# A change to a kernel

A Trainium2 kernel in Tile. Each change is traced through the code before it is run; then its result is given, and at the end why.

## The inputs

From the reference program:

~~~python
kernel_name = 'mk_adj_resnorm_d2_adj_512_b98d68'
def setup_inputs(seed: int = 0):
    np.random.seed(seed)
    _w = jnp.asarray
    def _rec_inputs():
        import jax
        import jax.numpy as jnp
        _gk = jax.random.key(seed)
        x = -0.0002928 + 1 * jax.random.normal(jax.random.fold_in(_gk, 1), (32, 512, 512), jnp.float32)
        _a = jax.random.bernoulli(jax.random.fold_in(_gk, 2), 0.0625, (512, 512))
        _a = jnp.logical_or(_a, jnp.swapaxes(_a, -1, -2))
        _a = jnp.logical_or(_a, jnp.eye(512, dtype=bool))
        _af = _a.astype(jnp.float32)
        adj = _af
        return x, adj
    x, adj = _rec_inputs()
    def _L0_gnn_setup():
        import jax, jax.numpy as jnp
        import numpy as np
        B, N, D = (4, 2048, 512)
        H, HD = (8, 64)
        key = jax.random.key(seed)
        ks = jax.random.split(key, 6)
        x = jax.random.normal(ks[0], (B, N, D), dtype=jnp.float32)
        adj = (jax.random.uniform(ks[1], (N, N)) < 0.1).astype(jnp.float32)
        adj = jnp.maximum(adj, jnp.eye(N, dtype=jnp.float32))
        s = 0.02
        Wq = jax.random.normal(ks[2], (D, H * HD), dtype=jnp.float32) * s
        Wk = jax.random.normal(ks[3], (D, H * HD), dtype=jnp.float32) * s
        Wv = jax.random.normal(ks[4], (D, H * HD), dtype=jnp.float32) * s
        bq = jnp.zeros((H * HD,), dtype=jnp.float32)
        bk = jnp.zeros((H * HD,), dtype=jnp.float32)
        bv = jnp.zeros((H * HD,), dtype=jnp.float32)
        return {'x': x, 'adj': adj, 'Wq': Wq, 'bq': bq, 'Wk': Wk, 'bk': bk, 'Wv': Wv, 'bv': bv}
    _L0_gnn_all = _L0_gnn_setup()
    _L0_gnn_in = {k: v for k, v in _L0_gnn_all.items() if k in ('Wq', 'bq', 'Wk', 'bk', 'Wv', 'bv', )}
    del _L0_gnn_all
    def _L1_gnn_setup():
        import jax, jax.numpy as jnp
        import numpy as np
        B, N, D, O = (8, 4096, 512, 512)
        key = jax.random.key(seed)
        k1, k2, k3, k4 = jax.random.split(key, 4)
        x = jax.random.normal(k1, (B, N, D), dtype=jnp.float32)
        adj = jax.random.uniform(k2, (N, N), dtype=jnp.float32)
        weight = jax.random.normal(k3, (D, O), dtype=jnp.float32) * 0.02
        bias = jax.random.normal(k4, (O,), dtype=jnp.float32) * 0.02
        return {'x': x, 'adj': adj, 'weight': weight, 'bias': bias}
    _L1_gnn_all = _L1_gnn_setup()
    _L1_gnn_in = {k: v for k, v in _L1_gnn_all.items() if k in ('weight', 'bias', )}
    del _L1_gnn_all
    return {
        "x": x,
        "adj": adj,
        "L0_gnn_Wq": _L0_gnn_in["Wq"],
        "L0_gnn_bq": _L0_gnn_in["bq"],
        "L0_gnn_Wk": _L0_gnn_in["Wk"],
        "L0_gnn_bk": _L0_gnn_in["bk"],
        "L0_gnn_Wv": _L0_gnn_in["Wv"],
        "L0_gnn_bv": _L0_gnn_in["bv"],
        "L1_gnn_weight": _L1_gnn_in["weight"],
        "L1_gnn_bias": _L1_gnn_in["bias"],
    }
~~~

## The kernel

This version passes the check below. Parts that the changes do not touch are left out, as marked.

~~~python
from contextlib import ExitStack
import concourse.bass as bass
import concourse.tile as tile
from concourse import mybir
from concourse.masks import make_identity
from concourse._compat import with_exitstack
FP = mybir.dt.float32
FR = mybir.dt.float32r
I32 = mybir.dt.int32
U8 = mybir.dt.uint8
AF = mybir.ActivationFunctionType
ALU = mybir.AluOpType
AX = mybir.AxisListType
EPS = 1e-5
# ... lines 15 to 25 stand in the diff
BOUND = 1.0e20
def load_row(nc, pool, v, name):
    t = pool.tile([P, v.shape[0]], FP, name=name)
    nc.sync.dma_start(t, bass.AP(tensor=v.tensor, offset=v.offset, ap=[[0, P], [1, v.shape[0]]]))
    return t
def load_col(nc, pool, v, name):
    t = pool.tile([P, v.shape[0] // P], FP, name=name)
    nc.sync.dma_start(t, v.rearrange("(c p) -> p c", p=P))
    return t
def load_weight(pool, w, name, queue):
    t = pool.tile([P, w.shape[0] // P, w.shape[1]], FP, name=name)
# ... lines 37 to 39 left out
def general_kernel(ctx: ExitStack, tc, x, adj, Wq, bq, Wk, bk, Wv, bv, W1, b1, out):
    nc = tc.nc
    B, N, D = x.shape
    H = Wq.shape[1] // HD
    NB, DB = N // P, D // P
    root = float(HD) ** 0.5
    consts = ctx.enter_context(tc.tile_pool(name="g_consts", bufs=1))
    work = ctx.enter_context(tc.tile_pool(name="g_work", bufs=1))
    psum = ctx.enter_context(tc.tile_pool(name="g_psum", bufs=1, space=bass.MemoryType.PSUM))
    ident = consts.tile([P, P], FP, name="g_ident")
# ... lines 50 to 52 left out
    wq = load_weight(consts, Wq, "g_wq", nc.scalar)
    wk = load_weight(consts, Wk, "g_wk", nc.sync)
    wv = load_weight(consts, Wv, "g_wv", nc.scalar)
    w1 = load_weight(consts, W1, "g_w1", nc.scalar)
    bq_c = load_col(nc, consts, bq, "g_bq")
    bk_c = load_col(nc, consts, bk, "g_bk")
    bv_r = load_row(nc, consts, bv, "g_bv")
    b1_r = load_row(nc, consts, b1, "g_b1")
    adj_s = consts.tile([P, NB, N], FP, name="g_adj")
# ... lines 62 to 64 left out
    def transpose(dst, src):
        for c in range(NB):
            pt = psum.tile([P, NB, P], FP, name="g_pt")
            for m in range(NB):
                nc.tensor.transpose(pt[:, m, :], src[:, c, m * P:(m + 1) * P], ident)
            nc.vector.tensor_copy(dst[:, :, c * P:(c + 1) * P], pt)
    def product(dst, left, right, bias=None, col=None):
# ... lines 72 to 94 left out
    adjT = consts.tile([P, NB, N], FP, name="g_adjT")
    transpose(adjT, adj_s)
    with tc.For_i(0, B, 1) as b:
# ... lines 98 to 104 left out
        product(q, wq, flip, col=bq_c)
        product(k, wk, flip, col=bk_c)
        product(v, flip, wv, bias=bv_r)
# ... lines 108 to 139 left out
        product(z, y, w1)
        nc.vector.tensor_add(rows, rows, z)
        norm(rows)
        nc.sync.dma_start(out[bass.ds(b, 1)].rearrange("o (c p) d -> p (o c) d", p=P), rows)
def gnn_resnorm_kernel(tc, *args):
    nc = tc.nc
    with tc.tile_pool(name="verdict", bufs=1) as keep:
        verdict = keep.tile([1, 1], I32, name="verdict")
        fast_kernel(tc, verdict, *args)
        amiss = nc.values_load(verdict[0:1, 0:1], min_val=0, max_val=1,
# ... lines 150 to 155 stand in the diff
    B, N, D = x.shape
    H = Wq.shape[1] // HD
# ... lines 158 to 164 stand in the diff
    psum = ctx.enter_context(tc.tile_pool(name="psum", bufs=1, space=bass.MemoryType.PSUM))
    passing = ctx.enter_context(tc.tile_pool(name="passing", bufs=2, space=bass.MemoryType.DRAM))
# ... lines 167 to 181 stand in the diff
            place_squares(IN[b, d], x[b], d)
    def place_squares(t, rows, d):
# ... lines 184 to 209 stand in the diff
    nc.gpsimd.memset(ones, 1.0)
    eps = consts.tile([P, 1], FP, name="eps")
    nc.gpsimd.memset(eps, EPS)
    zero = consts.tile([P, 1], FP, name="zero")
    nc.gpsimd.memset(zero, 0.0)
    watched = consts.tile([P, 2, NB, GROUP], FP, name="watched")
    nc.gpsimd.memset(watched, 0.0)
    adjT = consts.tile([P, NB, N], FR, name="adjT")
    inexact = consts.tile([P, NB], FP, name="inexact")
    gap = consts.tile([P, NB, N], U8, name="gap")
    def adjacency(c):
        turned = work.tile([P, N], FP, name="attT")
        nc.vector.transpose(turned, adj_s[:, c, :, :].rearrange("p j f -> p (j f)"))
# ... lines 223 to 319 stand in the diff
            RSTD[b + which] = work.tile([P, 2 * NB], FP, name="rstd", bufs=3)
            SHIFT[b + which] = work.tile([P, 2 * NB], FP, name="shift", bufs=3)
        st = work.tile([P, nc.vector.BN_STATS_DIM], FP, name="bnst")
        nc.vector.bn_stats(st, X[b][:, c, :])
        nc.vector.bn_aggr(STAT[b + which][:, which * NB + c, :], st)
    def square_root(t, slots):
        nc.scalar.activation(RSTD[t][:, slots], STAT[t][:, slots, 1], AF.Sqrt, bias=eps)
    def invert_root(t, slots):
        rstd = RSTD[t][:, slots]
        nc.vector.reciprocal(rstd, rstd)
        nc.vector.scalar_tensor_tensor(SHIFT[t][:, slots], STAT[t][:, slots, 0], -1.0, rstd,
                                       op0=ALU.mult, op1=ALU.mult)
    def normalise(t, slot):
# ... lines 333 to 433 stand in the diff
        later = []
        for hp in range(g * PAIRS, (g + 1) * PAIRS):
            for j in range(NB):
                e = E[b, hp, j] = work.tile([P, 2, N], FP, name="e", bufs=8)
# ... lines 438 to 444 stand in the diff
                                                   op0=ALU.mult, op1=ALU.add)
                nc.scalar.activation(e, e, AF.Exp, scale=1.0 / root)
            added = [(add_exponentials, b, hp, j) for j in range(1, NB)]
            if hp % PAIRS:
                later = added
            else:
                run(added)
        return later
    def add_exponentials(b, hp, j):
        if j == 1:
            ES[b, hp] = work.tile([P, 2, N], FP, name="es", bufs=PAIRS)
        nc.gpsimd.tensor_add(ES[b, hp], ES[b, hp] if j > 1 else E[b, hp, 0], E[b, hp, j])
    def attend(b, hp):
        po = bank(N)
# ... lines 459 to 471 stand in the diff
        at = AT[b, hp] = work.tile([P, N], FP, name="attT")
        if (b, hp // PAIRS) == (B - 1, HP // PAIRS - 1):
            nc.scalar.activation(at, po, AF.Copy)
            return
        nc.vector.transpose(at, po)
        TURNED[b, hp] = passing.tile([P, N], FP, name="turned")
        nc.sync.dma_start(TURNED[b, hp], at)
    def fetch_rows(b, hp):
        rows = ROWS[b, hp] = work.tile([P, NB, P], FP, name="rows")
        turned = TURNED.pop((b, hp)).rearrange("(i r) (c j f) -> j r c i f", r=SQ, c=NB, f=SQ)
        for j in range(P // SQ):
            nc.sync.dma_start(rows[j * SQ:(j + 1) * SQ, :, :].rearrange("p c (i f) -> p c i f", f=SQ), turned[j])
    def fold_squares(b, hp):
# ... lines 485 to 498 stand in the diff
            nc.sync.dma_start(PASSED[b, hp // PAIRS], part.rearrange("p i c h -> p i (c h)"))
    def fetch_parts(b, g):
        part = PART[b, g].rearrange("p a c h -> p a (c h)")
        passed = PASSED.pop((b, g)).rearrange("(a r) i x -> i r a x", r=SQ)
        for i in range(P // SQ):
            nc.sync.dma_start(part[i * SQ:(i + 1) * SQ, :, :], passed[i])
    def add_up(b, g):
        both = work.tile([P, 2, NB, GROUP], FP, name="inverse")
        total, inverse = both[:, 0, :, :], both[:, 1, :, :]
        nc.vector.tensor_reduce(total, PART.pop((b, g)).rearrange("p a c h -> p c h a"), axis=AX.X, op=ALU.add)
        nc.vector.reciprocal(inverse, total)
        nc.gpsimd.tensor_add(watched, watched, both)
        INVERSE[b, g] = inverse
    def inverse_of(b, hp):
        first = 2 * hp % GROUP
# ... lines 514 to 521 left out
        cols = X[b][:, :, hp * P:(hp + 1) * P]
        nc.gpsimd.tensor_add(cols, cols, ROWS.pop((b, hp)))
    def last_residual(b, hp):
        pt = bank(NB, 2, HD)
# ... lines 526 to 528 left out
        cols = X[b][:, :, hp * P:(hp + 1) * P]
        nc.vector.tensor_add(cols, pt.rearrange("p c s d -> p c (s d)"), cols)
    def judge():
        seen = consts.tile([P, 3], FP, name="seen")
        nc.vector.tensor_reduce(seen[:, 0:2], watched.rearrange("p k c h -> p k (c h)"), axis=AX.X, op=ALU.add)
        nc.vector.tensor_reduce(seen[:, 2:3], inexact, axis=AX.X, op=ALU.add)
        well = consts.tile([P, 4], FP, name="well")
        nc.vector.tensor_scalar(well[:, 0:2], seen[:, 0:2], BOUND, None, op0=ALU.is_le)
        nc.vector.tensor_scalar(well[:, 2:3], seen[:, 2:3], 0.0, None, op0=ALU.is_equal)
        nc.vector.tensor_reduce(well[:, 3:4], well[:, 0:3], axis=AX.X, op=ALU.min)
        return well[:, 3:4]
    def run(units):
        for unit in units:
            unit[0](*unit[1:])
    still = work.tile([P, N], FP, name="attT")[:, 0:P]
    nc.vector.memset(still, 0.0)
# ... lines 545 to 597 stand in the diff
        lo, hi = which * NB, (which + 1) * NB
        return [(square_root, t, slice(lo, hi)), (invert_root, t, slice(lo, hi))] + [
# ... lines 600 to 607 stand in the diff
        merged = []
# ... lines 609 to 756 stand in the diff
    import numpy as np
    import concourse.bacc as bacc
    from concourse.bass_utils import run_bass_kernel_spmd
    nc = bacc.Bacc("TRN2", target_bir_lowering=False, num_devices=1)
    arrays, args = {}, []
    for name in _INS:
        a = np.ascontiguousarray(inputs[name])
        arrays[f"in_{name}_dram"] = a
        args.append(nc.dram_tensor(f"in_{name}_dram", a.shape, mybir.dt.from_np(a.dtype), kind="ExternalInput").ap())
    shape = arrays["in_x_dram"].shape
# ... lines 767 to 771 left out
~~~

## The check

Each version is built for the chip and then run in the instruction-level simulator with its race detector on. The run must end, and the outputs must be finite and agree with the reference within bounds. A version can fail by a data race, a semaphore race, a deadlock, NaN or inf, wrong values, a read of memory that it has not written, or a refusal by the build. The simulator fills memory that was never written with NaN and refuses most reads of bytes that still belong to an earlier tile. Tile gives a tile its slot at its first write; tiles of one tag take their slots in the order in which the code first writes them, while other ready work may be reordered; a deadlock over slots is found when the kernel is built.

## Change 1, to the kernel above

~~~diff
--- before.py
+++ after.py
@@ -15,11 +15,8 @@
 NEG = -1.0e9
 P = 128
 HD = 64
-FACTORS = {1: ("A11", "B11"), 2: ("A12", "B21"), 3: ("S4", "B22"), 4: ("A22", "T4"),
-           5: ("S1", "T1"), 6: ("S2", "T2"), 7: ("S3", "T3")}
-ORDER = (1, 5, 6, 7, 2, 3, 4)
-A_AT = {"A11": 0, "A12": 1, "A21": 2, "S3": 2, "A22": 3, "S1": 4, "S2": 5, "S4": 6}
-B_AT = {"B11": 0, "B21": 1, "B12": 2, "T3": 2, "B22": 3, "T1": 4, "T2": 5, "T4": 6}
+EPSILON = 2.0 ** -12
+SHRINK = 1.0 - 2.0 ** -13
 SQ = 32
 XIN = 4
 GROUP = 4
@@ -150,6 +147,7 @@
                                skip_runtime_bounds_check_because="it is a comparison's result, 0 or 1")
         with tc.If(amiss > 0):
             general_kernel(tc, *args)
+HIGH, REST, BOTH = 0, 1, 2
 @with_exitstack
 def fast_kernel(ctx: ExitStack, tc, verdict, x, adj, Wq, bq, Wk, bk, Wv, bv, W1, b1, out):
     nc = tc.nc
@@ -158,7 +156,7 @@
     HP = H // 2
     NB = N // P
     DB = D // P
-    assert N == 512 and D == 512 and H * HD == D and B > 2
+    assert N == 512 and D == 512 and H * HD == D and B > 3
     root = float(HD) ** 0.5
     consts = ctx.enter_context(tc.tile_pool(name="consts", bufs=1))
     work = ctx.enter_context(tc.tile_pool(name="work", bufs=2))
@@ -167,15 +165,19 @@
     ctx.enter_context(tc.manual_schedule())
     def bank(*shape):
         return psum.tile([P, *shape], FP, name="bank", tag="bank", bufs=8)
+    def plain(t):
+        return t.bitcast(FP)
     X, IN = {}, {}
-    half = N // 2
+    def rows_tile(b):
+        if b == B - 1:
+            return work.tile([P, NB, D], FP, name="xlast", tag="wv", bufs=1)
+        return work.tile([P, NB, D], FP, name="xs", bufs=2)
     def load(b):
-        X[b] = work.tile([P, NB, D], FP, name="xT" if b == B - 1 > 1 else "xs", bufs=1 if b == B - 1 > 1 else 2)
+        X[b] = rows_tile(b)
         nc.sync.dma_start(X[b], x[b].rearrange("(c p) d -> p c d", p=P))
-    def load_block(b, c, cols=slice(0, D)):
-        if (b, c) not in IN:
-            IN[b, c] = work.tile([P, D], FP, name="xin", bufs=XIN)
-        nc.sync.dma_start(IN[b, c][:, cols], x[b, c * P:(c + 1) * P, cols])
+    def load_block(b, c):
+        IN[b, c] = work.tile([P, D], FP, name="xin", bufs=XIN)
+        nc.sync.dma_start(IN[b, c], x[b, c * P:(c + 1) * P, :])
     def load_squares(b):
         for d in range(DB):
             IN[b, d] = work.tile([P, N // SQ, SQ], FP, name="xin", bufs=XIN)
@@ -184,26 +186,26 @@
         for i in range(P // SQ):
             cols = rows[:, d * P + i * SQ:d * P + (i + 1) * SQ]
             nc.sync.dma_start(t[i * SQ:(i + 1) * SQ, :, :], cols.rearrange("(j r) f -> r j f", r=SQ))
-    def load_factors(w, name, t=None):
-        if t is None:
-            t = consts.tile([P, 7, 2, half], FP, name=name)
-        for s in range(2):
-            nc.sync.dma_start(t[:, 2 * s:2 * s + 2, :, :].rearrange("p a c f -> p (a c) f"),
-                              w[:, s * half:(s + 1) * half].rearrange("(c p) f -> p c f", p=P))
-        return t
-    wq = consts.tile([P, 7, 2, half], FP, name="wq")
-    def load_factor(name, r, c):
-        nc.sync.dma_start(wq[:, B_AT[name], :, :], Wq[r * half:(r + 1) * half, c * half:(c + 1) * half].rearrange(
-            "(c p) f -> p c f", p=P))
-    for c in range(2):
-        load_block(0, c, slice(0, half))
-    load_factor("B11", 0, 0)
-    for c in range(2):
-        load_block(0, c, slice(half, D))
-    for c in (2, 3):
+    RAW = {}
+    def load_raw(which, w, m):
+        if m % 2 == 0:
+            RAW[which, m // 2] = work.tile([P, 2, DB, P], FP, name="e", bufs=8)
+        nc.sync.dma_start(RAW[which, m // 2][:, m % 2, :, :],
+                          w[:, m * P:(m + 1) * P].rearrange("(c p) f -> p c f", p=P))
+    def load_halves(which, w, name, bufs):
+        for i in range(2):
+            RAW[which, i] = work.tile([P, 2, D], FP, name=name, bufs=bufs)
+            nc.sync.dma_start(RAW[which, i], w[2 * i * P:2 * (i + 1) * P, :].rearrange("(c p) f -> p c f", p=P))
+    load_block(0, 0)
+    load_raw("q", Wq, 0)
+    for c in range(1, NB):
         load_block(0, c)
-    for name, r, c in (("B21", 1, 0), ("B12", 0, 1), ("B22", 1, 1)):
-        load_factor(name, r, c)
+    load_raw("k", Wk, 0)
+    bq_c = load_col(nc, consts, bq, "bq_c")
+    bk_c = load_col(nc, consts, bk, "bk_c")
+    for m in range(1, DB):
+        load_raw("q", Wq, m)
+        load_raw("k", Wk, m)
     ident = consts.tile([P, P], FP, name="ident")
     make_identity(nc, ident)
     ones = consts.tile([P, 1], FP, name="ones")
@@ -223,97 +225,102 @@
         nc.scalar.activation(adjT[:, c, :], turned, AF.Copy)
         nc.vector.tensor_scalar(gap[:, c, :], turned, 0.0, None, op0=ALU.is_equal)
     def look_for_low_half(c):
-        kept = work.tile([P, N], FR, name="high")
+        kept = work.tile([P, N], FR, name="kept", tag="turn")
         squares = adj_s[:, c, :, :].rearrange("p j f -> p (j f)")
         nc.scalar.activation(kept, squares, AF.Copy)
         cut = work.tile([P, N], FP, name="attT")
-        nc.vector.tensor_tensor(cut, squares, kept.bitcast(FP), op=ALU.not_equal)
+        nc.vector.tensor_tensor(cut, squares, plain(kept), op=ALU.not_equal)
         nc.vector.tensor_reduce(inexact[:, c:c + 1], cut, axis=AX.X, op=ALU.add)
     XT, QT, KT, V = {}, {}, {}, {}
-    def sum_weights(w, n):
-        b11, b21, b12, b22, t1, t2, t4 = (w[:, i, :, :] for i in range(7))
-        nc.vector.tensor_sub(*((t1, b12, b11), (b12, b22, b12), (t2, b22, t1), (t4, b21, t2))[n])
-    def combine(w, bias, which=range(4)):
-        for n in which:
-            sum_weights(w, n)
-        width = bias.shape[1] // 2
-        nc.vector.tensor_sub(bias[:, width:], bias[:, width:], bias[:, :width])
-    def combine_rows(t, engine=nc.gpsimd, which=range(3)):
-        a11, a12, a21, _, s1, s2, s4 = (t[:, i, :, :] for i in range(7))
-        for n in which:
-            engine.tensor_sub(*((s2, s1, a11), (a21, a11, a21), (s4, a12, s2))[n])
-    def x_transpose(b, c, sides=(0, 1)):
-        if b not in XT:
-            XT[b] = work.tile([P, 7, 2, half], FP, name="xT", bufs=1)
-        xt = XT[b]
-        pt = bank(2, 2, P)
-        for d in (2 * s + k for s in sides for k in range(2)):
-            nc.tensor.transpose(pt[:, d // 2, d % 2, :], IN[b, c][:, d * P:(d + 1) * P], ident)
-        below, cols, lo, hi = c // 2, slice(c % 2 * P, (c % 2 + 1) * P), sides[0], sides[-1] + 1
-        nc.scalar.activation(xt[:, 2 * below + lo:2 * below + hi, :, cols], pt[:, lo:hi, :, :], AF.Copy)
-        if below:
-            nc.vector.tensor_add(xt[:, A_AT["S1"], :, cols], pt[:, 1, :, :], xt[:, A_AT["A21"], :, cols])
+    def split_high(high, a):
+        nc.scalar.activation(high, a, AF.Copy, scale=EPSILON * SHRINK)
+    def split_rest(rest, high, a):
+        nc.vector.scalar_tensor_tensor(rest, plain(high), -1.0 / EPSILON, a, op0=ALU.mult, op1=ALU.add)
+    def split_both(both, high, rest, engine=nc.gpsimd):
+        engine.tensor_sub(both, plain(high), plain(rest))
+    def split_weight(high, rest, both, w, temp):
+        nc.scalar.activation(high, w, AF.Copy, scale=SHRINK / EPSILON)
+        nc.scalar.activation(temp, w, AF.Copy, scale=SHRINK)
+        nc.vector.scalar_tensor_tensor(rest, w, 1.0 / EPSILON, plain(high), op0=ALU.mult, op1=ALU.subtract)
+        nc.gpsimd.tensor_sub(both, plain(rest), plain(temp))
+    def factors(name="factors"):
+        return work.tile([P, 3, DB, N], FR, name=name, tag="factors", bufs=1)
+    def x_transpose(c):
+        if c == 0:
+            XT[0] = factors()
+        pt = bank(DB, P)
+        for d in range(DB):
+            nc.tensor.transpose(pt[:, d, :], IN[0, c][:, d * P:(d + 1) * P], ident)
+        high, rest, both = (XT[0][:, f, :, c * P:(c + 1) * P] for f in range(3))
+        split_high(high, pt)
+        split_rest(rest, high, pt)
+        split_both(both, high, rest)
+    TURN = {}
     def turn_squares(b, d):
+        TURN[b, d] = work.tile([P, N], FP, name="turn", bufs=2)
+        nc.vector.transpose(TURN[b, d], IN[b, d].rearrange("p j f -> p (j f)"))
+    def split_x(b, d):
         if d == 0:
-            XT[b] = work.tile([P, 7, 2, half], FP, name="xT", bufs=1)
-        xt = XT[b]
-        nc.vector.transpose(xt[:, d // 2:d // 2 + 3:2, d % 2, :],
-                            IN[b, d].rearrange("p j f -> p (j f)").rearrange("p (a n) -> p a n", a=2))
-    def sum_rows(b):
-        xt = XT[b]
-        nc.gpsimd.tensor_add(xt[:, A_AT["S1"], :, :], xt[:, A_AT["A21"], :, :], xt[:, A_AT["A22"], :, :])
-        combine_rows(xt)
-    def block_product(pm, t, w, i, turned=False, parts=(0, 1)):
-        left, right = FACTORS[i]
-        left, right = t[:, A_AT[left], :, :], w[:, B_AT[right], :, :]
-        if turned:
-            left, right = right, left
-        for r in parts:
-            for d in range(2):
-                nc.tensor.matmul(pm[:, r, :], left[:, d, r * P:(r + 1) * P], right[:, d, :],
-                                 start=(d == 0), stop=(d == 1))
-    def project(b, which, i, pm=None):
-        w, bias, store = {"q": (wq, bq_c, QT), "k": (wk, bk_c, KT), "v": (wv, bv_r, V)}[which]
-        values = which == "v"
-        if i == 1:
-            store[b] = [work.tile([P, NB, half] if values else [P, 2, N], FP, name=which, bufs=3 if values else 2) for _ in range(2)]
-        if values:
-            c11, c12 = (t[:, 0:2, :] for t in store[b])
-            c21, c22 = (t[:, 2:4, :] for t in store[b])
-        else:
-            c11, c12 = (t[:, :, 0:half] for t in store[b])
-            c21, c22 = (t[:, :, half:] for t in store[b])
-        if pm is None:
-            pm = bank(2, half)
-            block_product(pm, XT[b], w, i, turned=not values)
-        add = nc.vector.tensor_add
-        if i in (1, 5):
-            out_, s = (c11, 0) if i == 1 else (c22, 1)
-            if values:
-                add(out_, pm, bias[:, None, s * half:(s + 1) * half].to_broadcast([P, 2, half]))
-            else:
-                for r in range(2):
-                    nc.scalar.activation(out_[:, r, :], pm[:, r, :], AF.Identity,
-                                         bias=bias[:, 2 * s + r:2 * s + r + 1])
-        elif i == 6:
-            add(c12, pm, c11)
-        elif i == 7:
-            add(c21, pm, c12)
-            nc.gpsimd.tensor_add(c12, c12, c22)
-            nc.gpsimd.tensor_add(c22, c22, c21)
-        else:
-            into = {2: c11, 3: c12, 4: c21}[i]
-            add(into, pm, into)
+            XT[b] = factors()
+        high, rest, both = (XT[b][:, f, d, :] for f in range(3))
+        a = TURN.pop((b, d))
+        split_high(high, a)
+        split_rest(rest, high, a)
+        split_both(both, high, rest)
     def flips(b):
-        return [(turn_squares, b, d) for d in range(DB)] + [(sum_rows, b)] if b < B else []
-    def projections(b):
         if b >= B:
             return []
-        units = [(project, b, which, i) for which in "qkv" for i in ORDER]
-        for n in (5, 12):
-            units[n:n + 4] = units[n + 2:n + 4] + units[n:n + 2]
-        return units
-    STAT, RSTD, SHIFT, HIGH, LOW = {}, {}, {}, {}, {}
+        return [(turn_squares, b, 0), (turn_squares, b, 1), (split_x, b, 0), (turn_squares, b, 2), (split_x, b, 1),
+                (turn_squares, b, 3), (split_x, b, 2), (split_x, b, 3)]
+    SEQUENCE = [(which, m) for m in range(DB) for which in "qk"]
+    CHUNK, KEPT = {}, {}
+    AHEAD = 3
+    def chunks():
+        return [work.tile([P, DB, P], FR, name="stream", bufs=3 * AHEAD) for _ in range(3)]
+    def make_chunk(which, m):
+        CHUNK[0, which, m] = made = chunks()
+        w = RAW[which, m // 2][:, m % 2, :, :]
+        split_weight(*made, w, work.tile([P, DB, P], FR, name="temp", tag="turn"))
+        for f, part in enumerate(made):
+            KEPT[which, m, f] = passing.tile([P, DB, P], FP, name=f"kept_{which}{m}{f}", bufs=1)
+            nc.sync.dma_start(KEPT[which, m, f], plain(part))
+    def fetch_chunk(n):
+        b, (which, m) = n // len(SEQUENCE), SEQUENCE[n % len(SEQUENCE)]
+        if b >= B:
+            return
+        CHUNK[b, which, m] = chunks()
+        for f, part in enumerate(CHUNK[b, which, m]):
+            nc.sync.dma_start(plain(part), KEPT[which, m, f])
+    def three_passes(near, far, left, right):
+        for f, pm in ((HIGH, near), (REST, near), (BOTH, far)):
+            for d in range(DB):
+                nc.tensor.matmul(pm, left(f, d), right(f, d), start=(f != REST and d == 0),
+                                 stop=(f != HIGH and d == DB - 1))
+    def project(b, which, m):
+        bias, store = {"q": (bq_c, QT), "k": (bk_c, KT)}[which]
+        n = b * len(SEQUENCE) + SEQUENCE.index((which, m))
+        if b == 0 and n + AHEAD < len(SEQUENCE):
+            make_chunk(*SEQUENCE[n + AHEAD])
+        near, far = bank(N), bank(N)
+        w, xt = CHUNK.pop((b, which, m)), XT[b]
+        three_passes(near, far, lambda f, d: w[f][:, d, :], lambda f, d: xt[:, f, d, :])
+        if n + AHEAD >= len(SEQUENCE):
+            fetch_chunk(n + AHEAD)
+        t = store[b, m] = work.tile([P, N], FP, name=which, bufs=DB)
+        nc.scalar.activation(t, near, AF.Identity, bias=bias[:, m:m + 1], scale=1.0 + EPSILON)
+        nc.vector.tensor_add(t, far, t)
+    def project_values(b, r):
+        near, far = bank(N), bank(N)
+        xt = XT[b]
+        three_passes(near, far, lambda f, d: xt[:, f, d, r * P:(r + 1) * P], lambda f, d: wv[:, f, d, :])
+        t = V[b, r] = work.tile([P, N], FP, name="v", bufs=NB)
+        nc.vector.scalar_tensor_tensor(t, near, 1.0 + EPSILON, bv_r, op0=ALU.mult, op1=ALU.add)
+        nc.vector.tensor_add(t, far, t)
+    def projections(b):
+        return [(project, b, which, m) for which, m in SEQUENCE] if b < B else []
+    def values(b):
+        return [(project_values, b, r) for r in range(NB)] if b < B else []
+    STAT, RSTD, SHIFT, HIGHS, LOWS = {}, {}, {}, {}, {}
     def statistics(b, which, c):
         if b + which not in STAT:
             STAT[b + which] = work.tile([P, 2 * NB, 2], FP, name="stat", bufs=3)
@@ -333,101 +340,74 @@
         row = X[t - slot // NB][:, slot % NB, :]
         nc.scalar.activation(row, row, AF.Identity, bias=SHIFT[t][:, slot:slot + 1],
                              scale=RSTD[t][:, slot:slot + 1])
-    def split_high(b, d):
-        if b == B - 2 and d > 1:
-            both = work.tile([P, 2, NB, P], FR, name="k", bufs=2)
-            high, low = both[:, 0, :, :], both[:, 1, :, :]
+    def split(b, d):
+        cols = X[b][:, :, d * P:(d + 1) * P]
+        if b == B - 2:
+            high = work.tile([P, NB, P], FR, name="high", tag="q", bufs=DB)
+            low = work.tile([P, NB, P], FR, name="low", tag="k", bufs=DB)
         else:
-            high = work.tile([P, NB, P], FR, name="high")
-            low = work.tile([P, NB, P], FR, name="low")
-        HIGH[b, d], LOW[b, d] = high, low
-        nc.gpsimd.dma_start(high, X[b][:, :, d * P:(d + 1) * P])
-    def split_low(b, d):
-        cols = X[b][:, :, d * P:(d + 1) * P]
-        nc.vector.tensor_sub(LOW[b, d], cols, HIGH[b, d].bitcast(FP))
-        if b != B - 2:
+            halves = work.tile([P, 2, NB, P], FR, name="halves", tag="e", bufs=8)
+            high, low = halves[:, 0, :, :], halves[:, 1, :, :]
+        HIGHS[b, d], LOWS[b, d] = high, low
+        nc.scalar.activation(high, cols, AF.Copy)
+        if b == B - 2:
+            nc.vector.tensor_sub(low, cols, plain(high))
+        else:
+            nc.gpsimd.tensor_sub(low, cols, plain(high))
             nc.gpsimd.tensor_add(cols, cols, b1_r[:, None, d * P:(d + 1) * P].to_broadcast([P, NB, P]))
-    def split(b, d):
-        split_high(b, d)
-        split_low(b, d)
     def store(b, blocks=None):
         for c in blocks or ():
             nc.sync.dma_start(out[b, c * P:(c + 1) * P, :], X[b][:, c, :])
         if blocks is None:
             nc.sync.dma_start(out[b].rearrange("(c p) d -> p c d", p=P), X[b])
     def turn_over(b):
-        store(b - 2)
+        if b > 1:
+            store(b - 2)
         load(b)
-    YT, MIX = {}, {}
+    YT = {}
+    def split_y(b, d, pm):
+        high, rest, both = (YT[b][:, f, d, :] for f in range(3))
+        split_high(high, pm)
+        split_rest(rest, high, pm)
+        split_both(both, high, rest)
     def aggregate(b, d):
         if d == 0:
-            YT[b] = work.tile([P, 7, 2, half], FP, name="yT", bufs=1)
-        yt = YT[b]
-        pm = bank(2, half)
-        parts = [part[:, m, :] for part in (LOW.pop((b, d)), HIGH.pop((b, d))) for m in range(NB)]
+            YT[b] = factors()
+        pm = bank(N)
+        parts = [part[:, m, :] for part in (LOWS.pop((b, d)), HIGHS.pop((b, d))) for m in range(NB)]
         for n, part in enumerate(parts):
-            nc.tensor.matmul(pm.rearrange("p a n -> p (a n)"), part, adjT[:, n % NB, :],
-                             start=(n == 0), stop=(n == 2 * NB - 1))
-        nc.scalar.activation(yt[:, d // 2:d // 2 + 3:2, d % 2, :], pm, AF.Copy)
-        if d >= 2:
-            nc.vector.tensor_add(yt[:, A_AT["S1"], d % 2, :], pm[:, 1, :], yt[:, A_AT["A21"], d % 2, :])
-        if d == DB - 1:
-            combine_rows(yt)
+            nc.tensor.matmul(pm, part, adjT[:, n % NB, :], start=(n == 0), stop=(n == 2 * NB - 1))
+        split_y(b, d, pm)
     def split_rows(b, c):
-        if c > 1:
-            both = work.tile([P, 2, D], FR, name="k", bufs=2)
-            high, low = both[:, 0, :], both[:, 1, :]
-        else:
-            high = work.tile([P, D], FR, name="high")
-            low = work.tile([P, D], FR, name="low")
-        HIGH[b, c], LOW[b, c] = high, low
+        halves = work.tile([P, 2, D], FR, name="halves", tag="e", bufs=8)
+        high, low = halves[:, 0, :], halves[:, 1, :]
+        HIGHS[b, c], LOWS[b, c] = high, low
         row = X[b][:, c, :]
         nc.scalar.activation(high, row, AF.Copy)
-        nc.vector.tensor_sub(low, row, high.bitcast(FP))
+        nc.vector.tensor_sub(low, row, plain(high))
     def add_bias(b, c):
         nc.gpsimd.tensor_add(X[b][:, c, :], X[b][:, c, :], b1_r)
     def aggregate_rows(b):
-        yt = YT[b] = work.tile([P, 7, 2, half], FP, name="yT", bufs=1)
-        banks = [bank(2, half) for _ in range(DB)]
+        banks = [bank(N) for _ in range(DB)]
         for c in range(NB):
             for d, pm in enumerate(banks):
-                for part in (LOW[b, c], HIGH[b, c]):
-                    nc.tensor.matmul(pm.rearrange("p a n -> p (a n)"), part[:, d * P:(d + 1) * P], adjT[:, c, :],
-                                     start=(c == 0 and part is LOW[b, c]), stop=(c == NB - 1 and part is HIGH[b, c]))
+                for part in (LOWS[b, c], HIGHS[b, c]):
+                    nc.tensor.matmul(pm, part[:, d * P:(d + 1) * P], adjT[:, c, :],
+                                     start=(c == 0 and part is LOWS[b, c]), stop=(c == NB - 1 and part is HIGHS[b, c]))
+        YT[b] = factors()
         for d, pm in enumerate(banks):
-            block = yt[:, d // 2:d // 2 + 3:2, d % 2, :]
-            if d == 1:
-                nc.vector.tensor_copy(block, pm)
-            else:
-                nc.scalar.activation(block, pm, AF.Copy)
-            if d >= 2:
-                nc.vector.tensor_add(yt[:, A_AT["S1"], d % 2, :], pm[:, 1, :], yt[:, A_AT["A21"], d % 2, :])
-        combine_rows(yt)
-    def convolve(b, i):
-        pm = bank(2, half)
-        block_product(pm, YT[b], w1, i)
-        x11, x12, x21, x22 = (X[b][:, 2 * r:2 * r + 2, s * half:(s + 1) * half] for r in range(2) for s in range(2))
-        if i == 1:
-            MIX[b] = work.tile([P, 2, half], FP, name="mix", tag="q" if b >= B - 3 else "low", bufs=2)
-            nc.scalar.activation(MIX[b], pm, AF.Copy)
-        if i in (6, 7):
-            mixed = MIX[b]
-            if b == B - 1:
-                MIX[b] = work.tile([P, 2, half], FP, name="mix", tag="q", bufs=2)
-            nc.vector.tensor_add(MIX[b], pm, mixed)
-            for block in (x12,) if i == 6 else (x21, x22) if b == B - 1 else (x22,):
-                nc.gpsimd.tensor_add(block, block, MIX[b])
-        for block in {1: (x11,), 5: (x12, x22), 2: (x11,), 3: (x12,), 4: (x21,)}.get(i, ()):
-            if i > 1 or b < B - 1:
-                nc.vector.tensor_add(block, pm, block)
-        if i == 2 and b == B - 1:
-            nc.gpsimd.tensor_add(x11, x11, MIX[b])
-        if i == 4 and b < B - 1:
-            nc.gpsimd.tensor_add(x21, x21, MIX[b])
+            split_y(b, d, pm)
+    def convolve(b, r):
+        near, far = bank(N), bank(N)
+        yt = YT[b]
+        three_passes(near, far, lambda f, d: yt[:, f, d, r * P:(r + 1) * P], lambda f, d: w1[:, f, d, :])
+        row = X[b][:, r, :]
+        nc.vector.scalar_tensor_tensor(row, near, 1.0 + EPSILON, row, op0=ALU.mult, op1=ALU.add)
+        nc.vector.tensor_add(row, far, row)
     def aggregation(b):
         return [[(f, b, d) for d in range(DB)] if b >= 0 else [] for f in (split, aggregate)]
     def convolution(b):
-        return [(convolve, b, i) for i in (1, 2, 5, 6, 7, 3, 4)] if b >= 0 else []
+        return [(convolve, b, r) for r in range(NB)] if b >= 0 else []
     E, ES, OUT, AT, ROWS, SQUARES, PART, INVERSE, TURNED, PASSED = ({} for _ in range(10))
     PAIRS = GROUP // 2
     def scores(b, g):
@@ -438,7 +418,7 @@
                 ps = [bank(N) for _ in range(2)]
                 for s in range(2):
                     lanes = slice(s * HD, (s + 1) * HD)
-                    keys, queries = KT[b][hp // 2][lanes, hp % 2, :], QT[b][hp // 2][lanes, hp % 2, :]
+                    keys, queries = KT[b, hp][lanes, :], QT[b, hp][lanes, :]
                     nc.tensor.matmul(ps[s], keys[:, j * P:(j + 1) * P], queries, start=True, stop=True)
                 for s in range(2):
                     nc.vector.scalar_tensor_tensor(e[:, s, :], gap[:, j, :], NEG * root, ps[s],
@@ -459,13 +439,11 @@
         for j in range(NB):
             e = E.pop((b, hp, j))
             for s in range(2):
-                h = 2 * (hp % 2) + s
-                values = V[b][hp // 2][:, j, h * HD:(h + 1) * HD]
-                nc.tensor.matmul(po[s * HD:(s + 1) * HD, :], values, e[:, s, :],
+                h = 2 * hp + s
+                nc.tensor.matmul(po[s * HD:(s + 1) * HD, :], V[b, j][:, h * HD:(h + 1) * HD], e[:, s, :],
                                  start=(j == 0), stop=(j == NB - 1))
-        if (b, hp // PAIRS) != (B - 1, HP // PAIRS - 1):
-            late = (b, hp) == (0, 1)
-            SQUARES[b, hp] = work.tile([P, 2, N], FP, name="v" if late else "e", bufs=3 if late else 8)
+        if (b, hp // PAIRS) != (B - 1, HP // PAIRS - 1) and (b, hp) != (0, 1):
+            SQUARES[b, hp] = work.tile([P, 2, N], FP, name="e", bufs=8)
         OUT[b, hp] = po
     def turn_out(b, hp):
         po = OUT.pop((b, hp))
@@ -485,14 +463,18 @@
         if hp % PAIRS == 0:
             PART[b, hp // PAIRS] = work.tile([P, P // SQ, NB, GROUP], FP, name="part", bufs=1)
         part = PART[b, hp // PAIRS]
-        if (b, hp // PAIRS) == (B - 1, HP // PAIRS - 1):
-            square = work.tile([P, 2, N], FP, name="v", bufs=3)
+        es = ES.pop((b, hp))
+        if (b, hp // PAIRS) == (B - 1, HP // PAIRS - 1) or (b, hp) == (0, 1):
+            squares = [work.tile([P, N], FP, name="square", tag="turn") for _ in range(2)]
+            for s in range(2):
+                nc.vector.transpose(squares[s], es[:, s, :])
         else:
             square = SQUARES.pop((b, hp))
-        nc.vector.transpose(square.rearrange("p s n -> p (s n)"), ES.pop((b, hp)).rearrange("p s n -> p (s n)"))
+            nc.vector.transpose(square.rearrange("p s n -> p (s n)"), es.rearrange("p s n -> p (s n)"))
+            squares = [square[:, s, :] for s in range(2)]
         for s in range(2):
             nc.vector.tensor_reduce(part[:, :, :, 2 * (hp % PAIRS) + s].rearrange("p i c -> p c i"),
-                                    square[:, s, :].rearrange("p (c i f) -> p c i f", c=NB, f=SQ), axis=AX.X,
+                                    squares[s].rearrange("p (c i f) -> p c i f", c=NB, f=SQ), axis=AX.X,
                                     op=ALU.add)
         if hp % PAIRS == PAIRS - 1:
             PASSED[b, hp // PAIRS] = passing.tile([P, P // SQ, NB * GROUP], FP, name="passed")
@@ -545,53 +527,41 @@
     pm = bank(P)
     for _ in range(7):
         nc.tensor.matmul(pm, still, still, start=True, stop=True)
+    for c in range(NB):
+        x_transpose(c)
+        if c < AHEAD:
+            make_chunk(*SEQUENCE[c])
     first = projections(0)
-    for c in range(2):
-        x_transpose(0, c, (0,))
-    one, two = bank(2, half), bank(2, half)
-    block_product(one, XT[0], wq, 1, turned=True, parts=(0,))
-    for c in range(2):
-        x_transpose(0, c, (1,))
-    block_product(one, XT[0], wq, 1, turned=True, parts=(1,))
-    x_transpose(0, 2)
-    wk = consts.tile([P, 7, 2, half], FP, name="wk")
-    nc.scalar.activation(wk[:, 0, 0, 0:1], zero, AF.Copy)
-    bq_c = load_col(nc, consts, bq, "bq_c")
-    load_factors(Wk, "wk", wk)
-    bk_c = load_col(nc, consts, bk, "bk_c")
-    wv = load_factors(Wv, "wv")
+    load_halves("v", Wv, "e", 8)
     bv_r = load_row(nc, consts, bv, "bv_r")
-    adj_s = work.tile([P, NB, N // SQ, SQ], FP, name="yT", bufs=1)
+    adj_s = work.tile([P, NB, N // SQ, SQ], FP, name="xs", bufs=2)
     for c in range(NB):
         place_squares(adj_s[:, c, :, :], adj, c)
-    if B > 1:
-        load_squares(1)
-    load(0)
-    w1 = load_factors(W1, "w1")
+    wv = work.tile([P, 3, DB, N], FR, name="wv", bufs=1)
+    w1 = consts.tile([P, 3, DB, N], FR, name="w1")
+    w1_raw = work.tile([P, DB, D], FP, name="xs", bufs=2)
+    nc.sync.dma_start(w1_raw, W1.rearrange("(c p) f -> p c f", p=P))
     b1_r = load_row(nc, consts, b1, "b1_r")
-    if B > 1:
-        load(1)
-    x_transpose(0, 3)
-    block_product(two, XT[0], wq, 2, turned=True)
-    for n in (0, 2, 1):
-        sum_weights(wq, n)
-        combine_rows(XT[0], nc.vector, ({0: 0, 2: 1, 1: 2}[n],))
-    project(0, "q", 1, one)
-    combine(wq, bq_c, (3,))
-    run(first[1:3])
-    sum_weights(wk, 0)
-    run(first[3:4])
-    project(0, "q", 2, two)
-    combine(wk, bk_c, (1, 2, 3))
-    run(first[5:9])
-    combine(wv, bv_r)
-    run(first[9:10])
+    load_squares(1)
+    def split_matrix(t, w, d):
+        split_weight(*(t[:, f, d, :] for f in range(3)), w, work.tile([P, N], FR, name="temp", tag="turn"))
+    def split_values_weight(d):
+        split_matrix(wv, RAW["v", d // 2][:, d % 2, :], d)
+    def split_last_weight(d):
+        split_matrix(w1, w1_raw[:, d, :], d)
+    run(first[:5])
+    for d in range(DB):
+        split_values_weight(d)
+    run(first[5:6])
     for c in range(NB):
         adjacency(c)
-        run(first[10 + c:11 + c])
-    run(first[14:16])
     later = scores(0, 0)
-    run(first[16:18] + later + first[18:])
+    run(later)
+    run(first[6:])
+    run(values(0))
+    run(flips(1))
+    for d in range(DB):
+        split_last_weight(d)
     def norm(t, which):
         if t - which < 0:
             return []
@@ -600,8 +570,8 @@
             (normalise, t, slot) for slot in range(lo, hi)]
     def folds(b, g):
         return [(fold_squares, b, hp) for hp in range(g * PAIRS, (g + 1) * PAIRS)]
-    def survey(b):
-        return [(statistics, b, 1, c) for c in range(NB)] if b >= 0 else []
+    def survey(b, which=1):
+        return [(statistics, b, which, c) for c in range(NB)] if b >= 0 else []
     def residuals(b, g):
         return [[(f, b, hp) for hp in range(g * PAIRS, (g + 1) * PAIRS)] for f in (scale_rows, add_rows)]
     def merge(units, behind):
@@ -609,148 +579,109 @@
         for k in range(max(len(units), len(behind))):
             merged += units[k:k + 1] + (behind[k] if k < len(behind) else [])
         return merged
-    def units_of(b):
-        made, turned = projections(b + 1), flips(b + 2)
-        splits, gathered = aggregation(b - 1)
+    def first_slot(b):
         old, seen = norm(b - 1, 1), survey(b - 2)
-        fresh, young = ([(statistics, b - 1, 0, c) for c in range(NB)], norm(b - 1, 0)) if b else ([], [])
+        fresh, young = survey(b - 1, 0), norm(b - 1, 0)
         scaled, added = residuals(b, 0)
         if b == B - 1:
-            first, second = folds(b, 1)
-            fetched = [(fetch_parts, b, 1)]
-            behind = [fresh[:2], fresh[2:], young[:1] + scaled[:1], young[1:3] + [first], young[3:5] + [second],
-                      young[5:] + fetched + splits[:1], splits[1:] + scaled[1:]]
-            return [merge(convolution(b - 2), behind),
-                    added + gathered[:2] + seen + gathered[2:3] + old[:2] + gathered[3:]]
-        ready = [(turn_over, b)] if b > 1 else []
-        if old:
-            behind = [seen[:2], seen[2:], old[:2], old[2:4] + fresh[:2], old[4:] + ready + fresh[2:]] + [
-                [u] for u in young]
-        elif b:
-            behind = [ready + fresh] + [[u] for u in young]
-            behind += [[(look_for_low_half, c)] for c in range(NB)]
+            behind = [fresh + scaled[:1], young + scaled[1:] + added + folds(b, 1)[:1],
+                      folds(b, 1)[1:] + [(fetch_parts, b, 1)]]
+            return [(add_up, b, 0)] + merge(convolution(b - 2), behind)
+        ready = [(turn_over, b)]
+        if b == 0:
+            behind = [[(look_for_low_half, c) for c in range(2)], [(look_for_low_half, c) for c in range(2, 4)],
+                      ready, [], [], []]
         else:
-            behind = [[]] + [[(sum_weights, w1, n)] for n in range(4)]
-        behind += [[] for _ in range(11 - len(behind))]
-        behind += [splits[:1], scaled + added, splits[1:2]]
-        slot0 = merge(made[:16], behind)
-        values = made[16:]
+            behind = [seen[:2], seen[2:] + old[:2], old[2:] + fresh[:2], ready + fresh[2:], young[:2], young[2:]]
+        behind += [scaled + added]
+        return [(add_up, b, 0)] + merge(projections(b + 1), behind)
+    def second_slot(b):
+        splits, gathered = aggregation(b - 1)
         scaled, added = residuals(b, 1)
-        slot1 = values[:3] + gathered[:1] + splits[2:3] + gathered[1:2] + splits[3:] + scaled[:1]
-        slot1 += values[3:]
-        if b == B - 2 > 0:
-            slot1 += [(load, B - 1)]
-        slot1 += gathered[2:3] + turned[:1] + gathered[3:]
+        if b == B - 1:
+            return splits + gathered
+        units = merge(values(b + 1), [splits[:1], splits[1:2], splits[2:3], splits[3:]])
+        units += [(add_up, b, 1)] + gathered[:2] + scaled[:1] + gathered[2:] + [(take_scores, b + 1, 0)]
+        if b == B - 2:
+            units += [(load, B - 1)]
         convolved = convolution(b - 1) if b < B - 2 else []
-        slot1 += merge(convolved, [scaled[1:] + added[:1] + turned[1:2], turned[2:3], turned[3:4], [], [], [],
-                                   added[1:] + turned[4:]])
-        return [slot0, slot1]
-    GROUPS = H // GROUP
-    groups = [(b, g) for b in range(B) for g in range(GROUPS)]
-    for i, (b, g) in enumerate(groups):
-        for hp in range(g * PAIRS, (g + 1) * PAIRS):
-            attend(b, hp)
-            if i < len(groups) - 1 and (i or hp == 0):
-                fold_squares(b, hp)
-            if hp % PAIRS == PAIRS - 1 and i < len(groups) - 1:
-                fetch_rows(b, hp - 1)
-                if i:
+        units += merge(convolved, [scaled[1:] + added[:1], added[1:]])
+        return units + flips(b + 2)
+    def take_scores(b, g):
+        run(scores(b, g))
+    for b in range(B):
+        for g in range(H // GROUP):
+            last = (b, g) == (B - 1, H // GROUP - 1)
+            late = b == g == 0
+            for hp in range(g * PAIRS, (g + 1) * PAIRS):
+                attend(b, hp)
+                if not last and not (late and hp == 1):
+                    fold_squares(b, hp)
+                if hp % PAIRS == PAIRS - 1 and not last:
+                    fetch_rows(b, hp - 1)
+                    if not late:
+                        fetch_parts(b, g)
+                turn_out(b, hp)
+                if hp % PAIRS == PAIRS - 1 and not last:
+                    fetch_rows(b, hp)
+            if g == 0:
+                later = scores(b, 1)
+                if late:
+                    fold_squares(b, 1)
                     fetch_parts(b, g)
-            turn_out(b, hp)
-            if i == hp == 0:
-                run(flips(1))
-            if hp % PAIRS == PAIRS - 1 and i < len(groups) - 1:
-                fetch_rows(b, hp)
-        if g == 0:
-            slots = units_of(b)
-        if i < len(groups) - 1:
-            later = scores(*groups[i + 1])
-            if i == 0:
-                fold_squares(b, 1)
-                fetch_parts(b, g)
-            slots[g].insert(3 if i else 8, (add_up, b, g))
-        if g == 0 and b + 2 < B:
-            load_squares(b + 2)
-        for unit in slots[g]:
-            run([unit])
-            if unit[0] == convolve or unit[0] == project and unit[3] == 7:
+                if b + 2 < B:
+                    load_squares(b + 2)
+                units = first_slot(b)
+                run(units[:2])
                 run(later)
-                later = []
-        run(later)
-        later = []
-    add_up(B - 1, GROUPS - 1)
+                run(units[2:])
+            else:
+                run(second_slot(b))
+    add_up(B - 1, H // GROUP - 1)
     t = B - 1
-    rest, last = convolution(t - 1), convolution(t)
+    rest, final = convolution(t - 1), convolution(t)
     for hp in range(HP - PAIRS, HP):
         last_residual(t, hp)
     for c in range(NB):
         statistics(t, 0, c)
     for c in range(NB):
         add_bias(t - 1, c)
-    run(rest[:1])
-    run(norm(t - 1, 1)[2:])
-    if t > 1:
-        store(t - 2)
-    ahead = norm(t, 0)
-    run(ahead[:1] + rest[1:2] + ahead[1:2])
-    seen = survey(t - 1)
+    ahead, behind = norm(t, 0), survey(t - 2) + norm(t - 1, 1)
+    run(rest[:1] + ahead[:2] + rest[1:2])
     for c in range(NB):
         run(ahead[2 + c:3 + c])
         split_rows(t, c)
-        if c == 0:
-            add_bias(t, c)
-        if c == 2:
-            well = judge()
-        run(rest[2 + c:3 + c])
-        if c > 0:
-            add_bias(t, c)
-    run(rest[2 + NB:])
+        add_bias(t, c)
+        if c < 2:
+            run(rest[2 + c:3 + c])
+    run(behind)
+    store(t - 2)
     aggregate_rows(t)
-    halves = {}
-    spare = work.tile([P, NB, 2, nc.vector.BN_STATS_DIM], FP, name="part", bufs=1)
-    def half_statistics(c, s):
-        if c not in halves:
-            halves[c] = spare[:, c, :, :]
-        nc.vector.bn_stats(halves[c][:, s, :], X[t][:, c, s * half:(s + 1) * half])
-    def close(c):
-        nc.vector.bn_aggr(STAT[t + 1][:, NB + c, :], halves[c])
+    well = judge()
+    run(survey(t - 1))
+    next_ = norm(t, 1)
     for table, name, shape in ((STAT, "stat", (2 * NB, 2)), (RSTD, "rstd", (2 * NB,)), (SHIFT, "shift", (2 * NB,))):
         table[t + 1] = work.tile([P, *shape], FP, name=name, bufs=3)
-    next_ = norm(t, 1)
-    run(seen[:2])
-    beside = {1: seen[2:3], 2: seen[3:] + next_[:1], 5: next_[1:4], 6: next_[4:]}
-    upper, lower = slice(NB, NB + 2), slice(NB + 2, 2 * NB)
-    for unit in last:
-        run([unit] + beside.get(unit[2], []))
-        if unit[2] == 7:
-            for c in range(2):
-                half_statistics(c, 0)
-        if unit[2] == 6:
+    for r, unit in enumerate(final):
+        run([unit])
+        statistics(t, 1, r)
+        slot = slice(NB + r, NB + r + 1)
+        square_root(t + 1, slot)
+        invert_root(t + 1, slot)
+        if r == NB - 1:
+            row = X[t][:, r, :]
+            nc.vector.tensor_scalar(row, row, STAT[t + 1][:, NB + r, 0:1], RSTD[t + 1][:, NB + r:NB + r + 1],
+                                    op0=ALU.subtract, op1=ALU.mult)
+        else:
+            normalise(t + 1, NB + r)
+        store(t, [r])
+        if r == 0:
+            run(next_)
             store(t - 1)
-        if unit[2] == 3:
-            for c in range(2):
-                half_statistics(c, 1)
-                close(c)
-            square_root(t + 1, upper)
-        if unit[2] == 7:
+        if r == 1:
             pm = bank(N)
             nc.tensor.matmul(pm[0:1, 0:1], well, ones[:, 0:1], start=True, stop=True)
             nc.vector.tensor_scalar(verdict, pm[0:1, 0:1], P - 0.5, None, op0=ALU.is_lt)
-    invert_root(t + 1, upper)
-    for c in range(2):
-        normalise(t + 1, NB + c)
-        store(t, [c])
-    for c in (2, 3):
-        half_statistics(c, 1)
-        half_statistics(c, 0)
-        close(c)
-    square_root(t + 1, lower)
-    invert_root(t + 1, lower)
-    normalise(t + 1, NB + 2)
-    row = X[t][:, 3, :]
-    nc.vector.tensor_scalar(row, row, STAT[t + 1][:, NB + 3, 0:1], RSTD[t + 1][:, NB + 3:NB + 4],
-                            op0=ALU.subtract, op1=ALU.mult)
-    store(t, [3, 2])
 _INS = ["x", "adj", "L0_gnn_Wq", "L0_gnn_bq", "L0_gnn_Wk", "L0_gnn_bk", "L0_gnn_Wv", "L0_gnn_bv",
         "L1_gnn_weight", "L1_gnn_bias"]
 def kernel(**inputs):
~~~

### Trace

1. Hunks in order.
- Constants: block-product tables out; `EPSILON` = 2^-12, `SHRINK` in.
- `HIGH, REST, BOTH`; assert `B > 3` (B = 32).
- `rows_tile`: X[31] takes tag `wv`, others `xs`.
- Prologue loads: raw Wq, Wk, Wv into tag `e`.
- `kept` moves to tag `turn`; new splits; tags `factors` (1), `turn` (2), `stream` (9), `q`, `k`, `v` (4); DRAM `KEPT`; two banks per product.
- `split`, `aggregate`, `convolve`: halves in `e`, or `q`/`k` for b = 30; YT shares `factors`.
- `scores`, `attend`: new indices.
- `fold_squares`: `turn` for (0,1) and the last group.
- Prologue compute: `adj_s`, `w1_raw` in `xs`.
- `first_slot`, `second_slot`, main loop, tail rewritten.

2. Does SBUF hold it? Bytes per partition, small tiles padded to 32.
- consts: w1 24576, adjT 8192, gap, bv_r, b1_r 6144, ident 512, watched 128, eight small 256: 39808.
- work, KiB: wv 24, factors 24, e 32, stream 18, xs 16, xin 8, q 8, k 8, v 8, es 8, attT 4, turn 4, rows 4: 166 KiB = 169984. part 256, inverse 256, stat 192, rstd and shift 192, bnst 64: 170944.
- With `verdict`, 210784. The Trainium skill, SBUF — State Buffer, leaves about 208 KiB = 212992 after the descriptor scratch. About 2,000 bytes remain.

3. Is the product right? Data: h = round(εsa), r = a − h/ε, `both` = h − r. Weight: H = round(sw/ε), R = w/ε − H, `temp` = εH, `both` = R − εH. `near` = hH + rR, `far` = (h − r)(R − εH). Then (1+ε)·near + far = hH + hR + εrH + εrR = (h + εr)(H + R) = εa · w/ε = aw. h and r are both near 2^-12·a, so rounding `both` to float32r costs 2^-12 times the format's relative error. `start=(f != REST and d == 0)` opens `near` at HIGH and `far` at BOTH, and REST accumulates. The two are separate `bank(N)` tiles, so neither start clears the other's bits.

4. Layouts. `RAW[which, m // 2][:, m % 2]` is [row in chunk d, d, column of block m]; as lhsT against `xt[:, f, d, :]` it gives features of block m by 512 nodes, with `bias[:, m:m + 1]`. `KT[b, hp][lanes, :]` is head 2hp+s. `RAW["v", d // 2][:, d % 2, :]` holds rows d·128 onward. `V[b, j][:, h * HD:...]`, h = 2hp+s ≤ 7, ends at column 512. The bias subtraction in `combine` left with the block products that needed it. Indices agree.

5. `stream`: chunks 0, 1, 2 fill all nine slots. `project` n = 0 calls `make_chunk(*SEQUENCE[3])` before its own `three_passes`. Is that a cycle? ScalarE's write of `high` waits for a chunk 0 tile, released by its `KEPT` store (issued earlier) and by the n = 0 matmuls. Those need XT[0], split earlier in `x_transpose(3)`, and two of the eight banks, of which only five were taken before. TensorE needs nothing from chunk 3, so the wait ends. n = 1 to 4 repeat this; banks of n − 1 are read before `make_chunk` of n on ScalarE. From n = 5, `fetch_chunk(n + AHEAD)` follows the matmuls: n = 5 fetches chunk 8 = (1, q, 0) from `KEPT["q", 0, f]`, written at c = 0. n = 253 asks for 256, b = 32, and returns. No cycle among the printed lines.

6. `e`, eight slots. Prologue holds four raw q/k tiles and two of Wv; `run(first[:5])` and `split_values_weight` free them before `scores(0, 0)` takes eight. `attend` frees four before each square is written. (0,1) folds after `scores(0, 1)` has filled the tag and uses `turn`. In `second_slot` four `halves` follow `attend(b, 3)`, and `gathered[2:]` precedes `take_scores`. The tail's four `halves` find the tag empty.

7. `factors`, one slot. XT[0], `values(0)`, `flips(1)`. b = 1: `projections(2)`, `values(2)`, YT[0], `convolution(0)`, `flips(3)`. b = 30: `values(31)`, YT[29], no convolve, `flips(32)` empty. b = 31: `convolution(29)`, then YT[30]. Tail: rest[0], rest[1], then rest[2], rest[3] under `c < 2`, then `aggregate_rows`. Every holder is consumed before the next first write.

8. `xs`, `wv`, others. `w1_raw` is freed by `split_last_weight`, `adj_s` by `look_for_low_half`, ahead of `turn_over(0)` and `turn_over(1)`. At b = 2: `seen`, `old` normalise X[0], then `ready` stores it and loads X[2]. `(load, B - 1)` follows `values(31)`, the last reader of `wv`. `projections(b + 1)` follows `scores(b, 1)`; `values(b + 1)` follows `attend(b, 3)`; b = 30 halves come after the last scores. `load_squares(b + 2)` follows `flips(b + 1)`. `part`: `add_up(b, 0)` opens `first_slot`, ahead of `folds(31, 1)`. `es`: both earlier tiles fold before the next pair is written. All close in program order.

9. Does each batch see every stage once? X[b]: load, residuals of both groups, `fresh`/`young` in `first_slot(b + 1)`, split with bias, convolve, `seen`/`old` in `first_slot(b + 2)`, store. X[29]: convolved in `first_slot(31)`, `behind`, `store(t - 2)`. X[30]: split without bias, `add_bias(t - 1, c)` before rest[0], `survey(t - 1)` into STAT[31] slots 4 to 7, `next_`, `store(t - 1)`. X[31]: row r convolved, `statistics(t, 1, r)` into STAT[32], normalised, stored. STAT 30, 31, 32 fill the three slots. Nothing is read unwritten. `scale_rows` is left out.

10. Operands. `split_both` and the GpSimd subtractions read SBUF only; `pt` and `pm` go to ScalarE and VectorE, one PSUM input each. `split_rest` reads `high`, so its read of the bank follows ScalarE's. The Trainium skill, DMA: Bandwidth & Descriptors, says a float32r destination always casts and needs GpSimd; `nc.sync.dma_start(plain(part), KEPT[...])` is float32 on both sides and copies bits already rounded. On a float32r matmul operand filled through a float32 view, and on GpSimd writing float32r, the Trainium skill does not say; both stay open as build risks.

11. Weighing. No printed line gives a fault certain on every schedule. Possible ones: a refusal over the float32r operands of step 10; a slot deadlock at `make_chunk` ahead of its releasing matmuls; space, with about 2,000 bytes spare. The riskiest access is the write of chunk 3 into a full `stream` tag, closed by `three_passes(near, far, lambda f, d: w[f][:, d, :], ...)`, which depends on nothing behind that write. The forecast is that the version passes.

Verdict before the run: it passes the check (chance of passing: 62 in 100).

### Result

The version passed the check. It also gave the right result on a Trainium2 chip.

## Why change 1 passed

A near version deadlocked:

~~~text
DeadlockException: Deadlock detected!
Tile temp2_657 (needed by I-659, InstActivation from kernel.py::243) is waiting for a slot of tag 'es' of pool 'work' (bufs=2); all of that tag's slots are held by es_482, es_518.
Tile bank_733 (needed by I-735, InstMatmult from kernel.py::422) is waiting for a slot of tag 'bank' (without tag= or offset=, a tile's tag is its name) of pool 'psum' (bufs=8); all of that tag's slots are held by bank_667, bank_685, bank_709, bank_710, bank_717, bank_718, bank_725, bank_726.
If the tiles on a line above must be live at the same time, raise bufs= for their tag or give some of them another tag.
  line 699, in kernel: with tile.TileContext(nc) as tc:
~~~

From that version to this one:

~~~diff
--- before.py
+++ after.py
@@ -544,13 +544,13 @@
     b1_r = load_row(nc, consts, b1, "b1_r")
     load_squares(1)
-    def split_matrix(t, w, i, temp):
-        split_weight(*(t[:, f, 2 * i:2 * i + 2, :] for f in range(3)), w, temp)
-    def split_values_weight(i):
-        split_matrix(wv, RAW["v", i], i, work.tile([P, 2, N], FR, name="temp2", tag="es", bufs=PAIRS))
-    def split_last_weight(i):
-        split_matrix(w1, w1_raw[:, 2 * i:2 * i + 2, :], i, work.tile([P, 2, N], FR, name="temp2", tag="es", bufs=PAIRS))
+    def split_matrix(t, w, d):
+        split_weight(*(t[:, f, d, :] for f in range(3)), w, work.tile([P, N], FR, name="temp", tag="turn"))
+    def split_values_weight(d):
+        split_matrix(wv, RAW["v", d // 2][:, d % 2, :], d)
+    def split_last_weight(d):
+        split_matrix(w1, w1_raw[:, d, :], d)
     run(first[:5])
-    for i in range(2):
-        split_values_weight(i)
+    for d in range(DB):
+        split_values_weight(d)
     run(first[5:6])
     for c in range(NB):
@@ -561,6 +561,6 @@
     run(values(0))
     run(flips(1))
-    for i in range(2):
-        split_last_weight(i)
+    for d in range(DB):
+        split_last_weight(d)
     def norm(t, which):
         if t - which < 0:
~~~

The tightest place is the scratch operand `temp` of `split_weight` in the prologue. The rule comes from the message and the code's order: a tile waits for a slot of its tag, so, where all of that tag's slots are held, at least one of the holders must be released by work that does not stand behind the waiting write.

The near version gave `temp2` `tag="es", bufs=PAIRS`. `split_values_weight` was safe there, because it runs before `scores(0, 0)`. `split_last_weight` runs after `scores(0, 0)` and `run(later)`, which fill both slots; es_482 and es_518 are `ES[0, 0]` and `ES[0, 1]`, the only tiles named `es` written by then. Only `fold_squares`, on VectorE in the main loop, frees them. I-659, at line 243, `nc.scalar.activation(temp, w, AF.Copy, scale=SHRINK)`, stalls ScalarE. The second piece's `high` sits behind it, VectorE's `rest` needs that `high`, and the folds come later still. The bank line is likely a consequence: two `attend` banks and three score pairs, eight in all, wait for VectorE. Tile found this while building, so no program existed.

The passing version uses `work.tile([P, N], FR, name="temp", tag="turn")`, one `d` at a time. At `split_last_weight` the earlier holders of `turn` are the `TURN` tiles of `flips(1)`, already read by `split_x`. Each `temp` is freed by `nc.gpsimd.tensor_sub(both, plain(rest), plain(temp))` in the same call.

The trace in hindsight. Steps 5 to 8, the slot walks, decided it, but no step followed the `temp` tiles in `turn`, the scratch whose `es` tag broke the near version; step 11 named `stream` as riskiest.

Step 8 is false in "both earlier tiles fold before the next pair is written": at b = 0, `scores(b, 1)` writes `ES[0, 2]` before `fold_squares(b, 1)`; the one slot freed by the first fold suffices.

The sums recount: 39808, 170944, 210784, about 2,000 spare. The `bnst` size in step 2 and the size of r in step 3 were guesses; step 9 rested on the left-out `scale_rows`. The build settles space, `stream` and the float32r refusal; the chip run gave right values with those operands.

To carry over. When a change lends a scratch tile the tag of another buffer, list that tag's live holders at each call site and, where they hold all of its slots, check that at least one of them is released by work that does not depend on anything queued behind the scratch tile's first write.
